# A change to a kernel

A Trainium2 kernel in Tile for eight cores. Each change is traced through the code before it is run; then its result is given, and at the end why.

## The inputs

From the reference program:

~~~python
kernel_name = 'mk_decoder_postln_d1_seqx_r8_4095b5'
~~~

The reference program's inputs, by name, type and shape, before any split over the cores:

~~~text
x: bfloat16 [64, 128, 128]
ctx_1024: bfloat16 [64, 120, 128]
L0_attn_Wq: bfloat16 [128, 128]
L0_attn_bq: bfloat16 [128]
L0_attn_Wk: bfloat16 [128, 128]
L0_attn_bk: bfloat16 [128]
L0_attn_Wv: bfloat16 [128, 128]
L0_attn_bv: bfloat16 [128]
L0_attn_Wo: bfloat16 [128, 128]
L0_attn_bo: bfloat16 [128]
L0_xattn_ln_m_g: bfloat16 [128]
L0_xattn_ln_m_b: bfloat16 [128]
L0_xattn_ln_l_g: bfloat16 [128]
L0_xattn_ln_l_b: bfloat16 [128]
L0_xattn_Wq: bfloat16 [128, 1024]
L0_xattn_Wkv: bfloat16 [128, 2048]
L0_xattn_Wout: bfloat16 [1024, 128]
L0_ffn_gate_w: bfloat16 [8, 128]
L0_ffn_w_gate: bfloat16 [8, 128, 176]
L0_ffn_w_up: bfloat16 [8, 128, 176]
L0_ffn_w_down: bfloat16 [8, 176, 128]
L0_ffn_sw_gate: bfloat16 [128, 352]
L0_ffn_sw_up: bfloat16 [128, 352]
L0_ffn_sw_down: bfloat16 [352, 128]
~~~

## The kernel

This version passes the check below. Parts that the changes do not touch are left out, as marked.

~~~python
from contextlib import nullcontext
from concourse import mybir
NB = 8
NP = NB // 2
H = 16
EPS = 1e-5
FP = mybir.dt.float32
BF = mybir.dt.bfloat16
HF = mybir.dt.float16
I32 = mybir.dt.int32
ACTF = mybir.ActivationFunctionType
ALU = mybir.AluOpType
AX = mybir.AxisListType
DEN_LO = 1e-30
DEN_HI = 1e20
def input_shard_spec():
    c = ("core_a", "core_b", "hbm")
    return {"x": (c, None, None), "ctx_1024": (c, None, None)}
def kernel(tc, ins, outs):
    nc = tc.nc
    out = outs[0]
    with (
# ... lines 23 to 26 left out
    ):
        def ps_s(name):
            return PS.tile([128, 1024], FP, name=name, tag="S")
        def ps_m(name, dt=FP):
            return PS.tile([128, 512 if dt == FP else 1024], dt, name=name, tag="mm")
        def ps_a(name, dt=FP):
            return PS.tile([128, 512 if dt == FP else 1024], dt, name=name, tag="av")
        ident = W.tile([128, 128], BF, name="ident")
        identh = W.tile([128, 128], HF, name="identh")
# ... lines 36 to 39 left out
        x_sb = P.tile([128, NB, 128], BF, name="x_sb")
        wqkvo = W.tile([128, 4, 128], BF, name="wqkvo")
        bias_in = W.tile([128, 8], BF, name="bias_in")
        bo_row = W.tile([1, 128], BF, name="bo_row")
        ctx_sb = P.tile([128, NB, 128], BF, name="ctx_sb")
        xr = ins["x"][:].rearrange("b t d -> t b d")
        cr = ins["ctx_1024"][:].rearrange("b t d -> t b d")
        nc.scalar.preload_act_table(ACTF.Softplus)
        def load_bias(eng, i, n):
            eng.dma_start(out=bias_in[:, i:i + 1], in_=ins[n][:].rearrange("(p o) -> p o", o=1))
        nc.sync.dma_start(out=x_sb[:, 0:4, :], in_=xr[:, 0:4, :])
# ... lines 51 to 55 left out
        wq_n = W.tile([128, 1024], BF, name="wq_n")
        wkv_n = W.tile([128, 2048], BF, name="wkv_n")
# ... lines 58 to 60 left out
        wout = W.tile([128, 8, 128], BF, name="wout")
        nc.sync.dma_start(out=wout[:], in_=ins["L0_xattn_Wout"][:].rearrange("(k p) d -> p k d", p=128))
        gw_n = W.tile([8, 128], BF, name="gw_n")
        nc.sync.dma_start(out=gw_n[:], in_=ins["L0_ffn_gate_w"][:, :])
        wg = W.tile([128, 1760], BF, name="wg")
        wu = W.tile([128, 1760], BF, name="wu")
        wd = W.tile([128, 14, 128], BF, name="wd")
# ... lines 68 to 78 left out
        hm = W.tile([128, 16], FP, name="hm")
# ... lines 80 to 84 left out
        m4 = W.tile([128, 4], FP, name="m4")
        nc.vector.tensor_reduce(out=m4[:], in_=hm[:].rearrange("p (g j) -> p j g", j=4), axis=AX.X, op=ALU.add)
        causal = W.tile([128, 128], BF, name="causal")
# ... lines 88 to 90 left out
        mask64 = W.tile([128, 64], BF, name="mask64")
        nc.vector.tensor_copy(out=mask64[0:64, :], in_=causal[0:64, 0:64])
        nc.vector.tensor_copy(out=mask64[64:128, :], in_=causal[64:128, 64:128])
        vs = P.tile([128, NB, H, 9], BF, name="vs")
        nc.gpsimd.memset(vs[:, :, :, 8:9], 1.0)
        for i, n in ((2, "L0_attn_bv"),):
            load_bias(nc.gpsimd, i, n)
# ... lines 98 to 100 left out
        ones_row = W.tile([1, 128], BF, name="ones_row")
        nc.vector.memset(ones_row[:], 1.0)
        ones_col = W.tile([128, 1], FP, name="ones_col")
        nc.vector.memset(ones_col[:], 1.0)
        nhalf = W.tile([128, 16], FP, name="nhalf")
        nc.vector.memset(nhalf[:], -0.5)
        eps1 = W.tile([128, 1], FP, name="eps1")
        nc.vector.memset(eps1[:], EPS)
        eps2 = W.tile([128, 1], FP, name="eps2")
        nc.vector.memset(eps2[:], EPS * EPS)
        esel = W.tile([8, 128], BF, name="esel")
# ... lines 112 to 116 left out
        def transpose(o, i, n=128):
            nc.tensor.transpose(o, i, (identh if i.dtype == HF else ident)[0:n, 0:n])
        wT = W.tile([128, 4, 128], BF, name="wT")
# ... lines 120 to 124 left out
        xT = P.tile([128, NB, 128], BF, name="xT")
        qsp = P.tile([128, NB * 128], BF, name="qsp")
        ksp = P.tile([128, NB * 128], BF, name="ksp")
        qexp = P.tile([128, 4, NB * 128], BF, name="qexp")
        ktok = P.tile([64, NB, 128], BF, name="ktok")
        def project(g):
            gs = slice(g * 4, (g + 1) * 4)
            xT_ps = ps_a("xT_ps", BF)
            for b in range(4):
                transpose(xT_ps[:, b * 128:(b + 1) * 128], x_sb[:, g * 4 + b, :])
            xTg = xT[:, gs, :].rearrange("p b t -> p (b t)")
            nc.vector.tensor_copy(out=xTg, in_=xT_ps[:, 0:512])
            cols = slice(g * 512, (g + 1) * 512)
            for i, dst in ((0, qsp), (1, ksp)):
                pp = ps_m("pp")
                nc.tensor.matmul(pp[:], lhsT=wT[:, i, :], rhs=xTg, start=True, stop=True)
                nc.scalar.activation(out=dst[:, cols], in_=pp[:], func=ACTF.Softplus, bias=bias_in[:, i:i + 1])
        def expand(p):
            c2 = slice(p * 256, (p + 1) * 256)
            for j in range(4):
                nc.vector.tensor_scalar(out=qexp[:, j, c2], in0=qsp[:, c2], scalar1=m4[:, j:j + 1], scalar2=None, op0=ALU.mult)
        def project_v(g):
            gs = slice(g * 4, (g + 1) * 4)
            vp = ps_m("vp")
            for b in range(4):
                nc.tensor.matmul(vp[:, b * 128:(b + 1) * 128], lhsT=xT[:, g * 4 + b, :], rhs=wT[:, 2, :], start=True, stop=True)
            nc.scalar.copy(out=vs[:, gs, :, 0:8], in_=vp[:].rearrange("p (b h e) -> p b h e", b=4, h=H))
            kt_ps = ps_a("kt_ps", BF)
            for b in range(4):
                transpose(kt_ps[0:64, b * 128:(b + 1) * 128], ksp[:, (g * 4 + b) * 128:(g * 4 + b) * 128 + 64])
            nc.scalar.copy(out=ktok[:, gs, :].rearrange("p b t -> p (b t)"), in_=kt_ps[0:64, 0:512])
        def bn(y, st, mv, b, rows=128):
            nc.vector.bn_stats(out=st[0:rows, b, :], in_=y)
            nc.vector.bn_aggr(out=mv[0:rows, b, :], in_=st[0:rows, b, :])
        def stat_tiles(name, n):
            return (R.tile([128, n, 6], FP, name=name + "_st", tag=name + "_st"),
                    R.tile([128, n, 2], FP, name=name + "_mv", tag=name + "_mv"))
        preload = []
        def rstd_act(mv, n, mul, add, name, rows=128):
            t = R.tile([128, n], FP, name=name + "_t", tag=name + "_t")
            r = R.tile([128, n], FP, name=name, tag=name)
            with tc.issue_after(preload[0]) if preload else nullcontext():
                nc.scalar.activation(out=t[0:rows, :], in_=mv[0:rows, :, 1], func=ACTF.Ln, scale=mul, bias=add[0:rows, :])
            nc.scalar.activation(out=r[0:rows, :], in_=t[0:rows, :], func=ACTF.Exp, scale=-0.5)
            return r
        def rstd_pow(mv, n, name):
            t = R.tile([128, n], FP, name=name + "_t", tag=name + "_t")
            r = R.tile([128, n], FP, name=name, tag=name)
            nc.gpsimd.tensor_scalar(out=t[:], in0=mv[:, :, 1], scalar1=EPS, scalar2=None, op0=ALU.add)
            nc.gpsimd.tensor_tensor(out=r[:], in0=t[:], in1=nhalf[:, 0:n], op=ALU.pow)
            return r
        def normalise(eng, o, y, mv, r, b, rows=128):
            eng.tensor_scalar(out=o, in0=y, scalar1=mv[0:rows, b, 0:1], scalar2=r[0:rows, b:b + 1], op0=ALU.subtract, op1=ALU.mult)
        kvT = P.tile([128, NB, 256], HF, name="kvT")
        nc.gpsimd.memset(kvT[:, :, 248:256], 0.0)
        x1 = P.tile([128, NB, 128], FP, name="x1")
        def self_attention(p):
            b0 = 2 * p
            pm = R.tile([128, 4, 2, 4, 64], BF, name="pm", tag="pm")
            for hh in range(2):
                s_ps = ps_s("s_ps")
                for r in range(2):
                    rg = hh * 2 + r
                    rows = slice(32 * rg, 32 * rg + 32)
                    for b in range(2):
                        for c in range(2):
                            t0 = (b0 + b) * 128 + c * 64
                            nc.tensor.matmul(
                                s_ps[64 * c:64 * c + 64, r * 512 + b * 256: r * 512 + (b + 1) * 256],
                                lhsT=ksp[rows, t0:t0 + 64], rhs=qexp[rows, :, t0:t0 + 64],
                                start=True, stop=True, tile_position=(32 * rg, 64 * c))
                nc.vector.tensor_tensor(
                    out=pm[:, hh * 2:hh * 2 + 2, :, :, :].rearrange("p r b j s -> p (r b j) s"),
                    in0=s_ps[:].rearrange("p (x s) -> p x s", s=64),
                    in1=mask64[:].unsqueeze(1).to_broadcast([128, 16, 64]), op=ALU.mult)
                yield
            kv_ps = ps_m("kv_ps")
            kvm = R.tile([128, 2, H, 9], BF, name="kvm", tag="kvm")
            for b in range(2):
                nc.tensor.matmul(kv_ps[:, b * 144:(b + 1) * 144], lhsT=ktok[:, b0 + b, :],
                                 rhs=vs[0:64, b0 + b, :, :].rearrange("p h e -> p (h e)"), start=True, stop=True)
# ... lines 206 to 211 left out
            for b in range(2):
# ... lines 213 to 215 left out
                for h in range(H):
                    for c in range(2):
                        rows = slice(64 * c, 64 * c + 64)
                        nc.tensor.matmul(o_ps[rows, b * 144 + h * 9:b * 144 + (h + 1) * 9],
                                         lhsT=pm[rows, h // 4, b, h % 4, :], rhs=vs[rows, b0 + b, h, :],
                                         start=(c == 0), stop=True, tile_position=(64 * c, 64 * c), skip_group_check=True)
                if b == 0:
                    yield
            ov = o_ps[:, 0:288].rearrange("p (x e) -> p x e", e=9)
            rd = R.tile([128, 2 * H], FP, name="rd", tag="rd")
            nc.vector.reciprocal(out=rd[:], in_=ov[:, :, 8])
            oa = R.tile([128, 2, 128], BF, name="oa", tag="oa")
# ... lines 228 to 233 left out
            oT = R.tile([128, 256], BF, name="oT", tag="oT")
# ... lines 235 to 237 left out
            for b in range(2):
                nc.tensor.matmul(a_ps[:, b * 128:(b + 1) * 128], lhsT=ones_row[:], rhs=bo_row[:], start=True, stop=False)
                nc.tensor.matmul(a_ps[:, b * 128:(b + 1) * 128], lhsT=oT[:, b * 128:(b + 1) * 128], rhs=wT[:, 3, :], start=False, stop=True)
            y1 = R.tile([128, 2, 128], FP, name="y1", tag="y1")
            nc.vector.tensor_tensor(out=y1[:], in0=a_ps[:, 0:256].rearrange("p (b d) -> p b d", b=2), in1=x_sb[:, b0:b0 + 2, :], op=ALU.add)
            st, mv = stat_tiles("a", 2)
            for b in range(2):
                bn(y1[:, b, :], st, mv, b)
            yield
            r12 = rstd_act(mv, 2, 1.0 + EPS, eps2, "r12")
            r1 = rstd_act(mv, 2, 1.0, eps1, "r1")
            xl = R.tile([128, 2, 128], HF, name="xl", tag="xl")
            for b in range(2):
                normalise(nc.vector, xl[:, b, :], y1[:, b, :], mv, r12, b)
            for b in range(2):
                normalise(nc.gpsimd, x1[:, b0 + b, :], y1[:, b, :], mv, r1, b)
            yield
            lT_ps = ps_m("lT_ps", HF)
            for b in range(2):
                transpose(lT_ps[:, b * 128:(b + 1) * 128], xl[:, b, :])
            nc.vector.tensor_scalar(
                out=kvT[:, b0:b0 + 2, 0:128], in0=lT_ps[:, 0:256].rearrange("p (b t) -> p b t", b=2),
                scalar1=bias_in[:, 5:6], scalar2=bias_in[:, 6:7], op0=ALU.mult, op1=ALU.add)
            yield
        wqT = W.tile([128, 8, 128], BF, name="wqT")
        wkT = W.tile([128, 8, 128], BF, name="wkT")
        mqk = W.tile([128, H, 128], HF, name="mqk")
        def merge_transposes(dst, src):
            t_ps = ps_m("t_ps", BF)
            for k in range(8):
                transpose(t_ps[:, k * 128:(k + 1) * 128], src[:, k * 128:(k + 1) * 128])
            nc.scalar.copy(out=dst[:].rearrange("p a b -> p (a b)"), in_=t_ps[:])
        def merge(q, dst):
            m_ps = ps_s("m_ps")
            for k in range(4):
                for o in range(2):
                    rows = slice(64 * o, 64 * o + 64)
                    nc.tensor.matmul(m_ps[:, o * 512 + k * 128: o * 512 + (k + 1) * 128],
                                     lhsT=wqT[rows, q * 4 + k, :], rhs=wkT[rows, q * 4 + k, :], start=True, stop=True)
            nc.scalar.copy(
                out=dst[:, q * 8:(q + 1) * 8, :].rearrange("p (k o) j -> p o k j", o=2),
                in_=m_ps[:].rearrange("p (o k j) -> p o k j", o=2, k=4))
        cn = P.tile([128, NB, 128], HF, name="cn")
        cst = P.tile([128, NB, 6], FP, name="cst")
        cmv = P.tile([128, NB, 2], FP, name="cmv")
        def context_norm(g, eng):
            for b in range(4 * g, 4 * g + 4):
                bn(ctx_sb[0:120, b, :], cst, cmv, b, 120)
            crs = rstd_act(cmv[:, 4 * g:4 * g + 4, :], 4, 1.0, eps1, "crs", 120)
            for b in range(4):
                normalise(eng, cn[0:120, 4 * g + b, :], ctx_sb[0:120, 4 * g + b, :], cmv[:, 4 * g:4 * g + 4, :], crs, b, 120)
        def context_transpose(g):
            cT_ps = ps_a("cT_ps", HF)
            for b in range(4):
                transpose(cT_ps[:, b * 128:b * 128 + 120], cn[0:120, g * 4 + b, :], 120)
            nc.vector.tensor_scalar(
                out=kvT[:, g * 4:(g + 1) * 4, 128:248],
                in0=cT_ps[:, 0:512].rearrange("p (b t) -> p b t", b=4)[:, :, 0:120],
                scalar1=bias_in[:, 3:4], scalar2=bias_in[:, 4:5], op0=ALU.mult, op1=ALU.add)
        NV = 3
        vbs = [P.tile([128, 2, H, 65], BF, name=f"vb{i}") for i in range(NV)]
        for v in vbs:
            nc.gpsimd.memset(v[:, :, :, 64:65], 1.0)
        rden = P.tile([128, NB, H], FP, name="rden")
        x2b = P.tile([128, NB, 128], HF, name="x2b")
        x2T = P.tile([128, NB * 128], HF, name="x2T")
        v2 = P.tile([128, NB], FP, name="v2")
        gwT = W.tile([128, 8], BF, name="gwT")
        qps = {}
        obs = {}
        y2s = {}
        def q_unit(p, j, m=mqk, dt=HF):
            if j == 0:
                qps[p] = R.tile([128, H, 2, 128], dt, name="qp", tag="qp")
            q_ps = ps_m("q_ps")
            for i in range(2):
                nc.tensor.matmul(q_ps[:, i * 256:(i + 1) * 256], lhsT=m[:, 2 * j + i, :], rhs=kvT[:, 2 * p:2 * p + 2, 0:128], start=True, stop=True)
            nc.vector.tensor_copy(out=qps[p][:, 2 * j:2 * j + 2, :, :].rearrange("p h b t -> p (h b t)"), in_=q_ps[:])
        def v_unit(bb, kt, hf):
            rows = 120 if kt else 128
            v_ps = ps_m("v_ps")
            nc.tensor.matmul(v_ps[0:rows, :], lhsT=kvT[:, bb, kt * 128:kt * 128 + rows],
                             rhs=wkv_n[:, 1024 + hf * 512: 1024 + (hf + 1) * 512], start=True, stop=True)
            nc.scalar.copy(out=vbs[bb % NV][0:rows, kt, hf * 8:(hf + 1) * 8, 0:64],
                           in_=v_ps[0:rows, :].rearrange("p (h e) -> p h e", h=8))
        def av_part(bb, hg, pT, o):
            vb = vbs[bb % NV]
            av = ps_a("av_ps")
            for h in range(4):
                for kt, rows in ((0, 128), (1, 120)):
                    nc.tensor.matmul(av[:, h * 65:(h + 1) * 65], lhsT=pT[0:rows, kt, h, :], rhs=vb[0:rows, kt, hg * 4 + h, :],
                                     start=(kt == 0), stop=(kt == 1))
            avv = av[:, 0:260].rearrange("p (h e) -> p h e", h=4)
            rd2 = rden[:, bb, hg * 4:(hg + 1) * 4]
            nc.vector.reciprocal(out=rd2, in_=avv[:, :, 64])
            nc.vector.tensor_tensor(out=o[:, hg * 4:(hg + 1) * 4, :], in0=avv[:, :, 0:64],
                                    in1=rd2.unsqueeze(2).to_broadcast([128, 4, 64]), op=ALU.mult)
        def hg_unit(bb, hg):
            p, b = bb // 2, bb % 2
            if hg == 0:
                obs[bb] = R.tile([128, H, 64], HF, name="o", tag="o")
            s_ps = ps_s("s2_ps")
            for kt in range(2):
                nc.tensor.matmul(s_ps[:, kt * 512:(kt + 1) * 512], lhsT=kvT[:, bb, kt * 128:(kt + 1) * 128],
                                 rhs=qps[p][:, hg * 4:(hg + 1) * 4, b, :], start=True, stop=True)
            pT = R.tile([128, 2, 4, 128], BF, name="pT", tag="pT", bufs=3)
            nc.scalar.activation(out=pT[:].rearrange("p k h q -> p (k h q)"), in_=s_ps[:], func=ACTF.Exp, scale=0.125)
            av_part(bb, hg, pT, obs[bb])
        def hg_slow(bb, hg):
            p, b = bb // 2, bb % 2
            if hg == 0:
                obs[bb] = R.tile([128, H, 64], BF, name="o_s", tag="o")
            s_ps = ps_s("ss_ps")
            sv = s_ps[:].rearrange("p (h k) -> p h k", h=4)
            for h in range(4):
                nc.tensor.matmul(sv[:, h, 0:248], lhsT=qps[p][:, hg * 4 + h, b, :], rhs=kvT[:, bb, 0:248], start=True, stop=True)
            mx = R.tile([128, 4], FP, name="mx_s", tag="mx_s")
            nc.vector.tensor_reduce(out=mx[:], in_=sv[:, :, 0:248], axis=AX.X, op=ALU.max)
            nc.vector.tensor_scalar(out=mx[:], in0=mx[:], scalar1=-0.125, scalar2=None, op0=ALU.mult)
            pr = R.tile([128, 4, 256], BF, name="pr_s", tag="pr_s")
            pt_ps = ps_m("pt_ps", BF)
            ptv = pt_ps[:].rearrange("p (k h q) -> p k h q", k=2, h=4)
            for h in range(4):
                nc.scalar.activation(out=pr[:, h, 0:248], in_=sv[:, h, 0:248], func=ACTF.Exp, scale=0.125, bias=mx[:, h:h + 1])
                for kt, rows in ((0, 128), (1, 120)):
                    transpose(ptv[0:rows, kt, h, :], pr[:, h, kt * 128:kt * 128 + rows])
            pT = R.tile([128, 2, 4, 128], BF, name="pT_s", tag="pT", bufs=3)
            for kt, rows in ((0, 128), (1, 120)):
                nc.vector.tensor_copy(out=pT[0:rows, kt, :, :], in_=ptv[0:rows, kt, :, :])
            av_part(bb, hg, pT, obs[bb])
        def finish(bb):
            p, b = bb // 2, bb % 2
            o = obs[bb]
            dt = o[:].dtype
            oT2_ps = ps_a("oT2_ps", dt)
            of = o[:].rearrange("p h e -> p (h e)")
            for k in range(8):
                transpose(oT2_ps[:, k * 128:(k + 1) * 128], of[:, k * 128:(k + 1) * 128])
            oT2 = R.tile([128, 8, 128], dt, name="oT2", tag="oT2")
            nc.vector.tensor_copy(out=oT2[:].rearrange("p k q -> p (k q)"), in_=oT2_ps[:])
            w_ps = ps_a("w_ps")
            for k in range(8):
                nc.tensor.matmul(w_ps[:, 0:128], lhsT=oT2[:, k, :], rhs=wout[:, k, :], start=(k == 0), stop=(k == 7))
            if b == 0:
                y2s[p] = (R.tile([128, 2, 128], FP, name="y2", tag="y2"),) + stat_tiles("b", 2)
            y2, st, mv = y2s[p]
            nc.vector.tensor_tensor(out=y2[:, b, :], in0=w_ps[:, 0:128], in1=x1[:, bb, :], op=ALU.add)
            bn(y2[:, b, :], st, mv, b)
        def norm2(p, pool_pow):
            y2, st, mv = y2s[p]
            r2 = rstd_pow(mv, 2, "r2p") if pool_pow else rstd_act(mv, 2, 1.0, eps1, "r2")
            nc.gpsimd.tensor_copy(out=v2[:, 2 * p:2 * p + 2], in_=r2[:])
            for b in range(2):
                normalise(nc.vector, x2b[:, 2 * p + b, :], y2[:, b, :], mv, r2, b)
            yield
            x2T_ps = ps_a("x2T_ps", HF)
            for b in range(2):
                transpose(x2T_ps[:, b * 128:(b + 1) * 128], x2b[:, 2 * p + b, :])
            nc.vector.tensor_copy(out=x2T[:, p * 256:(p + 1) * 256], in_=x2T_ps[:, 0:256])
            yield
        cbs = [P.tile([128, 512], BF, name=f"cb{g}") for g in range(2)]
        def router(g):
            l_ps = ps_a("l_ps")
            for b in range(4):
                nc.tensor.matmul(l_ps[:, b * 8:(b + 1) * 8], lhsT=x2T[:, (g * 4 + b) * 128:(g * 4 + b + 1) * 128], rhs=gwT[:], start=True, stop=True)
            lv = l_ps[:, 0:32].rearrange("p (b e) -> p b e", b=4)
            mx = R.tile([128, 4], FP, name="mx", tag="mx")
            nc.vector.tensor_reduce(out=mx[:], in_=lv, axis=AX.X, op=ALU.max)
            le = R.tile([128, 4, 8], FP, name="le", tag="le")
            nc.vector.tensor_tensor(out=le[:], in0=lv, in1=mx[:].unsqueeze(2).to_broadcast([128, 4, 8]), op=ALU.subtract)
            nc.scalar.activation(out=le[:], in_=le[:], func=ACTF.Exp)
            yield
            z = R.tile([128, 4], FP, name="z", tag="z")
            nc.vector.tensor_reduce(out=z[:], in_=le[:], axis=AX.X, op=ALU.add)
            nc.vector.reciprocal(out=z[:], in_=z[:])
            nc.vector.tensor_tensor(out=le[:], in0=le[:], in1=z[:].unsqueeze(2).to_broadcast([128, 4, 8]), op=ALU.mult)
            t8 = R.tile([128, 4, 8], FP, name="t8", tag="t8")
            for b in range(4):
                nc.vector.max(out=t8[:, b, :], in_=le[:, b, :])
            yield
            mk = R.tile([128, 4, 8], FP, name="mk", tag="mk")
            nc.vector.tensor_tensor(out=mk[:], in0=le[:], in1=t8[:, :, 1:2].to_broadcast([128, 4, 8]), op=ALU.is_ge)
            nc.vector.tensor_tensor(out=mk[:], in0=mk[:], in1=le[:], op=ALU.mult)
            z2 = R.tile([128, 4], FP, name="z2", tag="z2")
            nc.vector.tensor_tensor(out=z2[:], in0=t8[:, :, 0], in1=t8[:, :, 1], op=ALU.add)
            nc.vector.tensor_scalar(out=z2[:], in0=z2[:], scalar1=1e-20, scalar2=None, op0=ALU.add)
            nc.vector.reciprocal(out=z2[:], in_=z2[:])
            nc.vector.tensor_scalar(out=z2[:], in0=z2[:], scalar1=2.5, scalar2=None, op0=ALU.mult)
            cw = R.tile([128, 4, 8], BF, name="cw", tag="cw")
            nc.vector.tensor_tensor(out=cw[:], in0=mk[:], in1=z2[:].unsqueeze(2).to_broadcast([128, 4, 8]), op=ALU.mult)
            yield
            cT_ps2 = ps_a("cT_ps2", BF)
            for b in range(4):
                transpose(cT_ps2[0:8, b * 128:(b + 1) * 128], cw[:, b, :])
            cT = R.tile([8, 512], BF, name="cT", tag="cT")
            nc.vector.tensor_copy(out=cT[:], in_=cT_ps2[0:8, 0:512])
            yield
            cb_ps = ps_a("cb_ps")
            nc.tensor.matmul(cb_ps[:], lhsT=esel[:], rhs=cT[:], start=True, stop=True)
            nc.vector.tensor_copy(out=cbs[g][:], in_=cb_ps[:])
            yield
        outv = out[:].rearrange("b t d -> (b t d)").rearrange("(r q p f) -> q p r f", r=8, q=NP, p=128)
        pieces = [(128, 2), (96, 1)] + [(128, 2)] * 5 + [(128, 1)]
        hTs = {}
        mines = [P.tile([128, 256], BF, name=f"mine{p}") for p in range(NP)]
        def wcol(w, blk, m):
            if blk < 3:
                return w[:, blk * 128: blk * 128 + m]
            return w[:, 352:1760].rearrange("d (p j) -> d j p", j=11)[:, blk - 3, :]
        def ffn_up(g):
            cols = slice(g * 512, (g + 1) * 512)
            hT = R.tile([128, 14, 512], BF, name="hT", tag="hT")
            hTs[g] = hT
            blk = 0
            for m, n in pieces:
                g_ps = ps_s("g_ps")
                for k in range(n):
                    nc.tensor.matmul(g_ps[0:m, k * 512:(k + 1) * 512], lhsT=wcol(wg, blk + k, m), rhs=x2T[:, cols], start=True, stop=True)
                sg = R.tile([128, 2, 512], BF, name="sg", tag="sg", bufs=4)
                nc.scalar.activation(out=sg[0:m, 0:n, :].rearrange("p k t -> p (k t)"), in_=g_ps[0:m, 0:n * 512], func=ACTF.Silu)
                if blk >= 3:
                    eng = nc.gpsimd if blk in (3, 7, 11) else nc.vector
                    eng.tensor_tensor(out=sg[0:m, 0:n, :], in0=sg[0:m, 0:n, :], in1=cbs[g][:].unsqueeze(1).to_broadcast([128, n, 512]), op=ALU.mult)
                for k in range(n):
                    u_ps = ps_m("u_ps") if k == 0 else ps_a("u_ps2")
                    nc.tensor.matmul(u_ps[0:m, :], lhsT=wcol(wu, blk + k, m), rhs=x2T[:, cols], start=True, stop=True)
                    nc.vector.tensor_tensor(out=hT[0:m, blk + k, :], in0=u_ps[0:m, :], in1=sg[0:m, k, :], op=ALU.mult)
                blk += n
                yield
        def ffn_down(p):
            g, c0 = p // 2, (p % 2) * 256
            f_ps = ps_a("f_ps")
            st, mv = stat_tiles("f", 2)
            for j in range(2):
                o = f_ps[:, j * 128:(j + 1) * 128]
                tok = x2T[:, p * 256:(p + 1) * 256].rearrange("d (t j) -> d j t", j=2)[:, j, :]
                nc.tensor.matmul(o, lhsT=tok, rhs=identh[:], start=True, stop=False)
                for k in range(14):
                    rows = 96 if k == 2 else 128
                    nc.tensor.matmul(o, lhsT=hTs[g][0:rows, k, c0:c0 + 256].rearrange("f (t j) -> f j t", j=2)[:, j, :], rhs=wd[0:rows, k, :],
                                     start=False, stop=(k == 13))
            for j in range(2):
                bn(f_ps[:, j * 128:(j + 1) * 128], st, mv, j)
            r3 = rstd_pow(mv, 2, "r3")
            for j in range(2):
                normalise(nc.vector, mines[p][:, j * 128:(j + 1) * 128], f_ps[:, j * 128:(j + 1) * 128], mv, r3, j)
        def send(p):
            ev = P.tile([128, 8, 256], BF, name=f"ev{p}")
            with tc.collective(replica_groups=[list(range(8))], shared_outs=[ev[:]], sems=1) as cc:
                (recv,) = cc.sems
                cc.remote_dma_broadcast_einops(ev[:], mines[p][:], remote_sem=recv, repeat="R p f -> S p R f")
                cc.wait_inc(recv, 16, acquire=[ev[:]])
            for i in range(2):
                eng = nc.sync if i == 0 else nc.scalar
                eng.dma_start(out=outv[p, :, 4 * i:4 * i + 4, :], in_=ev[:, 4 * i:4 * i + 4, :])
        def run(*gens):
            gens = list(gens)
            while gens:
                for gen in list(gens):
                    try:
                        next(gen)
                    except StopIteration:
                        gens.remove(gen)
        def step(gen):
            return lambda: next(gen, None)
        AS = 9
        project(0)
        expand(0)
        a0 = self_attention(0)
        a1 = self_attention(1)
        next(a0)
        next(a0)
        project_v(0)
        expand(1)
        next(a0)
        next(a0)
        project(1)
        next(a0)
        preload.append(tc.keep_in_program_order(nc.scalar.preload_act_table_set("natural_log_exp_and_others")).ins)
        merge_transposes(wqT, wq_n)
        next(a0)
        merge_transposes(wkT, wkv_n)
        next(a0)
        merge(0, mqk)
        merge(1, mqk)
        context_norm(0, nc.gpsimd)
        next(a0)
        next(a1)
        next(a0)
        next(a1)
        context_transpose(0)
        for j in range(8):
            q_unit(0, j)
            if j < 4:
                v_unit(0, j // 2, j % 2)
            next(a1, None)
        gw_ps = ps_m("gw_ps", BF)
        nc.tensor.transpose(gw_ps[:, 0:8], gw_n[:], ident[0:8, 0:8])
        nc.vector.tensor_copy(out=gwT[:], in_=gw_ps[:, 0:8])
        a2, a3 = self_attention(2), self_attention(3)
        n20, n21 = norm2(0, False), norm2(1, False)
        n22, n23 = norm2(2, False), norm2(3, True)
        rt0, rt1 = router(0), router(1)
        side = {bb: [] for bb in range(8)}
        side[0] = [lambda: project_v(1), lambda: expand(2)] + [step(a2)] * 4 + [lambda: context_norm(1, nc.gpsimd)]
        side[1] = [(lambda j=j: q_unit(1, j)) for j in range(8)]
        side[2] = [step(n20)] * 2 + [step(a2)] * 6 + [lambda: context_transpose(1), lambda: expand(3)]
        side[3] = [(lambda j=j: q_unit(2, j)) for j in range(8)] + [step(a3)] * 3
        side[4] = [step(n21)] * 2 + [step(a3)] * 7 + [step(rt0)] * 2
        side[5] = [(lambda j=j: q_unit(3, j)) for j in range(8)] + [step(rt0)] * 4
        side[6] = [step(n22)] * 3
        for bb in range(8):
            s = side[bb]
            if bb < 7:
                vq = [(lambda k=k, bb=bb: v_unit(bb + 1, k // 2, k % 2)) for k in range(4)]
            else:
                vq = []
            for hg in range(4):
                hg_unit(bb, hg)
                if hg == 0 and bb:
                    finish(bb - 1)
                if hg < len(vq):
                    vq[hg]()
                for f in s[len(s) * hg // 4: len(s) * (hg + 1) // 4]:
                    f()
        finish(7)
        def tail():
            yield from n22
            yield from n23
            yield from check()
            yield from rt1
        cnt = R.tile([128, 1], FP, name="cnt", tag="cnt")
        okd = R.tile([128, NB * H], FP, name="okd", tag="okd")
        rall = rden[:].rearrange("p b h -> p (b h)")
        def check():
            ok1 = R.tile([128, NB * H], FP, name="ok1", tag="ok1")
            nc.vector.tensor_scalar(out=ok1[:], in0=rall, scalar1=DEN_LO, scalar2=None, op0=ALU.is_ge)
            nc.vector.tensor_scalar(out=okd[:], in0=rall, scalar1=DEN_HI, scalar2=None, op0=ALU.is_le)
            nc.vector.tensor_tensor(out=okd[:], in0=okd[:], in1=ok1[:], op=ALU.mult)
            yield
            okv = R.tile([128, NB], FP, name="okv", tag="okv")
            nc.vector.tensor_scalar(out=okv[:], in0=v2[:], scalar1=1e-18, scalar2=None, op0=ALU.is_ge)
            nc.vector.tensor_tensor(out=okd[:, 0:NB], in0=okd[:, 0:NB], in1=okv[:], op=ALU.mult)
            nc.vector.tensor_reduce(out=cnt[:], in_=okd[:], axis=AX.X, op=ALU.add)
            yield
            c_ps = ps_a("c_ps")
            nc.tensor.matmul(c_ps[0:1, 0:1], lhsT=cnt[:], rhs=ones_col[:], start=True, stop=True)
            flag = R.tile([1, 1], I32, name="flag", tag="flag")
            nc.vector.tensor_copy(out=flag[:], in_=c_ps[0:1, 0:1])
            flags.append(flag)
            yield
        flags = []
        run(ffn_up(0), tail())
# ... lines 591 to 593 left out
        with tc.If(n_ok < 128 * NB * H):
            preload.clear()
            mb = R.tile([128, H, 128], BF, name="mb", tag="mb", bufs=1)
            for q in range(2):
                merge(q, mb)
            for p in range(NP):
                for j in range(8):
                    q_unit(p, j, mb, BF)
                for b in range(2):
                    for k in range(4):
                        v_unit(2 * p + b, k // 2, k % 2)
                    for hg in range(4):
                        hg_slow(2 * p + b, hg)
                    finish(2 * p + b)
                run(norm2(p, False))
# ... lines 609 to 621 left out
~~~

## The check

Each version is built for the chip and then run in the instruction-level simulator with its race detector on. The run must end, and the outputs must be finite and agree with the reference within bounds. A version can fail by a data race, a semaphore race, a deadlock, NaN or inf, wrong values, a read of memory that it has not written, or a refusal by the build. The simulator fills memory that was never written with NaN and refuses most reads of bytes that still belong to an earlier tile. Tile gives a tile its slot at its first write; tiles of one tag take their slots in the order in which the code first writes them, while other ready work may be reordered; a deadlock over slots is found when the kernel is built.

## Change 1, to the kernel above

~~~diff
--- before.py
+++ after.py
@@ -91,6 +91,9 @@
         mask64 = W.tile([128, 64], BF, name="mask64")
         nc.vector.tensor_copy(out=mask64[0:64, :], in_=causal[0:64, 0:64])
         nc.vector.tensor_copy(out=mask64[64:128, :], in_=causal[64:128, 64:128])
+        negmask = W.tile([128, 8, 64], BF, name="negmask")
+        nc.vector.tensor_scalar(out=negmask[:], in0=mask64[:].unsqueeze(1).to_broadcast([128, 8, 64]), scalar1=3e38, scalar2=-3e38,
+                                op0=ALU.mult, op1=ALU.add)
         vs = P.tile([128, NB, H, 9], BF, name="vs")
         nc.gpsimd.memset(vs[:, :, :, 8:9], 1.0)
         for i, n in ((2, "L0_attn_bv"),):
@@ -182,27 +185,33 @@
             b0 = 2 * p
             pm = R.tile([128, 4, 2, 4, 64], BF, name="pm", tag="pm")
             for hh in range(2):
+                on_act = hh == 1
                 s_ps = ps_s("s_ps")
                 for r in range(2):
                     rg = hh * 2 + r
                     rows = slice(32 * rg, 32 * rg + 32)
+                    if on_act:
+                        nc.tensor.matmul(s_ps[:, r * 512:(r + 1) * 512], lhsT=ident[:], rhs=negmask[:].rearrange("p a s -> p (a s)"), start=True, stop=False,
+                                         skip_group_check=True)
                     for b in range(2):
                         for c in range(2):
                             t0 = (b0 + b) * 128 + c * 64
                             nc.tensor.matmul(
                                 s_ps[64 * c:64 * c + 64, r * 512 + b * 256: r * 512 + (b + 1) * 256],
                                 lhsT=ksp[rows, t0:t0 + 64], rhs=qexp[rows, :, t0:t0 + 64],
-                                start=True, stop=True, tile_position=(32 * rg, 64 * c))
-                nc.vector.tensor_tensor(
-                    out=pm[:, hh * 2:hh * 2 + 2, :, :, :].rearrange("p r b j s -> p (r b j) s"),
-                    in0=s_ps[:].rearrange("p (x s) -> p x s", s=64),
-                    in1=mask64[:].unsqueeze(1).to_broadcast([128, 16, 64]), op=ALU.mult)
-                yield
-            kv_ps = ps_m("kv_ps")
+                                start=not on_act, stop=True, tile_position=(32 * rg, 64 * c), skip_group_check=on_act)
+                pmv = pm[:, hh * 2:hh * 2 + 2, :, :, :].rearrange("p r b j s -> p (r b j) s")
+                if on_act:
+                    nc.scalar.activation(out=pmv, in_=s_ps[:].rearrange("p (x s) -> p x s", s=64), func=ACTF.Relu)
+                    kv_ps = ps_m("kv_ps")
+                    for b in range(2):
+                        nc.tensor.matmul(kv_ps[:, b * 144:(b + 1) * 144], lhsT=ktok[:, b0 + b, :],
+                                         rhs=vs[0:64, b0 + b, :, :].rearrange("p h e -> p (h e)"), start=True, stop=True)
+                else:
+                    nc.vector.tensor_tensor(out=pmv, in0=s_ps[:].rearrange("p (x s) -> p x s", s=64),
+                                            in1=mask64[:].unsqueeze(1).to_broadcast([128, 16, 64]), op=ALU.mult)
+                yield
             kvm = R.tile([128, 2, H, 9], BF, name="kvm", tag="kvm")
-            for b in range(2):
-                nc.tensor.matmul(kv_ps[:, b * 144:(b + 1) * 144], lhsT=ktok[:, b0 + b, :],
-                                 rhs=vs[0:64, b0 + b, :, :].rearrange("p h e -> p (h e)"), start=True, stop=True)
             for b in range(2):
                 nc.vector.tensor_tensor(
                     out=kvm[:, b, :, :], in0=kv_ps[:, b * 144:(b + 1) * 144].rearrange("p (h e) -> p h e", h=H),
@@ -219,8 +228,7 @@
                         nc.tensor.matmul(o_ps[rows, b * 144 + h * 9:b * 144 + (h + 1) * 9],
                                          lhsT=pm[rows, h // 4, b, h % 4, :], rhs=vs[rows, b0 + b, h, :],
                                          start=(c == 0), stop=True, tile_position=(64 * c, 64 * c), skip_group_check=True)
-                if b == 0:
-                    yield
+            yield
             ov = o_ps[:, 0:288].rearrange("p (x e) -> p x e", e=9)
             rd = R.tile([128, 2 * H], FP, name="rd", tag="rd")
             nc.vector.reciprocal(out=rd[:], in_=ov[:, :, 8])
@@ -238,27 +246,30 @@
             for b in range(2):
                 nc.tensor.matmul(a_ps[:, b * 128:(b + 1) * 128], lhsT=ones_row[:], rhs=bo_row[:], start=True, stop=False)
                 nc.tensor.matmul(a_ps[:, b * 128:(b + 1) * 128], lhsT=oT[:, b * 128:(b + 1) * 128], rhs=wT[:, 3, :], start=False, stop=True)
+            yield
             y1 = R.tile([128, 2, 128], FP, name="y1", tag="y1")
             nc.vector.tensor_tensor(out=y1[:], in0=a_ps[:, 0:256].rearrange("p (b d) -> p b d", b=2), in1=x_sb[:, b0:b0 + 2, :], op=ALU.add)
             st, mv = stat_tiles("a", 2)
             for b in range(2):
-                bn(y1[:, b, :], st, mv, b)
-            yield
+                nc.vector.bn_stats(out=st[:, b, :], in_=y1[:, b, :])
+            for b in range(2):
+                nc.vector.bn_aggr(out=mv[:, b, :], in_=st[:, b, :])
             r12 = rstd_act(mv, 2, 1.0 + EPS, eps2, "r12")
+            yield
+            xl = R.tile([128, 2, 128], HF, name="xl", tag="xl")
+            for b in range(2):
+                normalise(nc.vector, xl[:, b, :], y1[:, b, :], mv, r12, b)
             r1 = rstd_act(mv, 2, 1.0, eps1, "r1")
-            xl = R.tile([128, 2, 128], HF, name="xl", tag="xl")
-            for b in range(2):
-                normalise(nc.vector, xl[:, b, :], y1[:, b, :], mv, r12, b)
             for b in range(2):
                 normalise(nc.gpsimd, x1[:, b0 + b, :], y1[:, b, :], mv, r1, b)
             yield
             lT_ps = ps_m("lT_ps", HF)
             for b in range(2):
                 transpose(lT_ps[:, b * 128:(b + 1) * 128], xl[:, b, :])
+            yield
             nc.vector.tensor_scalar(
                 out=kvT[:, b0:b0 + 2, 0:128], in0=lT_ps[:, 0:256].rearrange("p (b t) -> p b t", b=2),
                 scalar1=bias_in[:, 5:6], scalar2=bias_in[:, 6:7], op0=ALU.mult, op1=ALU.add)
-            yield
         wqT = W.tile([128, 8, 128], BF, name="wqT")
         wkT = W.tile([128, 8, 128], BF, name="wkT")
         mqk = W.tile([128, H, 128], HF, name="mqk")
@@ -280,9 +291,10 @@
         cn = P.tile([128, NB, 128], HF, name="cn")
         cst = P.tile([128, NB, 6], FP, name="cst")
         cmv = P.tile([128, NB, 2], FP, name="cmv")
-        def context_norm(g, eng):
+        def context_stats(g):
             for b in range(4 * g, 4 * g + 4):
                 bn(ctx_sb[0:120, b, :], cst, cmv, b, 120)
+        def context_norm(g, eng):
             crs = rstd_act(cmv[:, 4 * g:4 * g + 4, :], 4, 1.0, eps1, "crs", 120)
             for b in range(4):
                 normalise(eng, cn[0:120, 4 * g + b, :], ctx_sb[0:120, 4 * g + b, :], cmv[:, 4 * g:4 * g + 4, :], crs, b, 120)
@@ -312,12 +324,15 @@
             q_ps = ps_m("q_ps")
             for i in range(2):
                 nc.tensor.matmul(q_ps[:, i * 256:(i + 1) * 256], lhsT=m[:, 2 * j + i, :], rhs=kvT[:, 2 * p:2 * p + 2, 0:128], start=True, stop=True)
+            yield
             nc.vector.tensor_copy(out=qps[p][:, 2 * j:2 * j + 2, :, :].rearrange("p h b t -> p (h b t)"), in_=q_ps[:])
-        def v_unit(bb, kt, hf):
+        def v_unit(bb, k):
+            kt, hf = k // 2, k % 2
             rows = 120 if kt else 128
             v_ps = ps_m("v_ps")
             nc.tensor.matmul(v_ps[0:rows, :], lhsT=kvT[:, bb, kt * 128:kt * 128 + rows],
                              rhs=wkv_n[:, 1024 + hf * 512: 1024 + (hf + 1) * 512], start=True, stop=True)
+            yield
             nc.scalar.copy(out=vbs[bb % NV][0:rows, kt, hf * 8:(hf + 1) * 8, 0:64],
                            in_=v_ps[0:rows, :].rearrange("p (h e) -> p h e", h=8))
         def av_part(bb, hg, pT, o):
@@ -332,7 +347,9 @@
             nc.vector.reciprocal(out=rd2, in_=avv[:, :, 64])
             nc.vector.tensor_tensor(out=o[:, hg * 4:(hg + 1) * 4, :], in0=avv[:, :, 0:64],
                                     in1=rd2.unsqueeze(2).to_broadcast([128, 4, 64]), op=ALU.mult)
-        def hg_unit(bb, hg):
+        pts = {}
+        def score(n):
+            bb, hg = n // 4, n % 4
             p, b = bb // 2, bb % 2
             if hg == 0:
                 obs[bb] = R.tile([128, H, 64], HF, name="o", tag="o")
@@ -340,9 +357,8 @@
             for kt in range(2):
                 nc.tensor.matmul(s_ps[:, kt * 512:(kt + 1) * 512], lhsT=kvT[:, bb, kt * 128:(kt + 1) * 128],
                                  rhs=qps[p][:, hg * 4:(hg + 1) * 4, b, :], start=True, stop=True)
-            pT = R.tile([128, 2, 4, 128], BF, name="pT", tag="pT", bufs=3)
-            nc.scalar.activation(out=pT[:].rearrange("p k h q -> p (k h q)"), in_=s_ps[:], func=ACTF.Exp, scale=0.125)
-            av_part(bb, hg, pT, obs[bb])
+            pts[n] = R.tile([128, 2, 4, 128], BF, name="pT", tag="pT", bufs=3)
+            nc.scalar.activation(out=pts[n][:].rearrange("p k h q -> p (k h q)"), in_=s_ps[:], func=ACTF.Exp, scale=0.125)
         def hg_slow(bb, hg):
             p, b = bb // 2, bb % 2
             if hg == 0:
@@ -365,6 +381,7 @@
             for kt, rows in ((0, 128), (1, 120)):
                 nc.vector.tensor_copy(out=pT[0:rows, kt, :, :], in_=ptv[0:rows, kt, :, :])
             av_part(bb, hg, pT, obs[bb])
+        slow = []
         def finish(bb):
             p, b = bb // 2, bb % 2
             o = obs[bb]
@@ -373,16 +390,22 @@
             of = o[:].rearrange("p h e -> p (h e)")
             for k in range(8):
                 transpose(oT2_ps[:, k * 128:(k + 1) * 128], of[:, k * 128:(k + 1) * 128])
+            yield
             oT2 = R.tile([128, 8, 128], dt, name="oT2", tag="oT2")
             nc.vector.tensor_copy(out=oT2[:].rearrange("p k q -> p (k q)"), in_=oT2_ps[:])
+            yield
             w_ps = ps_a("w_ps")
             for k in range(8):
                 nc.tensor.matmul(w_ps[:, 0:128], lhsT=oT2[:, k, :], rhs=wout[:, k, :], start=(k == 0), stop=(k == 7))
+            yield
             if b == 0:
                 y2s[p] = (R.tile([128, 2, 128], FP, name="y2", tag="y2"),) + stat_tiles("b", 2)
             y2, st, mv = y2s[p]
             nc.vector.tensor_tensor(out=y2[:, b, :], in0=w_ps[:, 0:128], in1=x1[:, bb, :], op=ALU.add)
             bn(y2[:, b, :], st, mv, b)
+            if b == 1:
+                yield
+                yield from norm2(p, not slow and p == NP - 1)
         def norm2(p, pool_pow):
             y2, st, mv = y2s[p]
             r2 = rstd_pow(mv, 2, "r2p") if pool_pow else rstd_act(mv, 2, 1.0, eps1, "r2")
@@ -393,6 +416,7 @@
             x2T_ps = ps_a("x2T_ps", HF)
             for b in range(2):
                 transpose(x2T_ps[:, b * 128:(b + 1) * 128], x2b[:, 2 * p + b, :])
+            yield
             nc.vector.tensor_copy(out=x2T[:, p * 256:(p + 1) * 256], in_=x2T_ps[:, 0:256])
             yield
         cbs = [P.tile([128, 512], BF, name=f"cb{g}") for g in range(2)]
@@ -448,21 +472,27 @@
             cols = slice(g * 512, (g + 1) * 512)
             hT = R.tile([128, 14, 512], BF, name="hT", tag="hT")
             hTs[g] = hT
-            blk = 0
-            for m, n in pieces:
-                g_ps = ps_s("g_ps")
-                for k in range(n):
-                    nc.tensor.matmul(g_ps[0:m, k * 512:(k + 1) * 512], lhsT=wcol(wg, blk + k, m), rhs=x2T[:, cols], start=True, stop=True)
-                sg = R.tile([128, 2, 512], BF, name="sg", tag="sg", bufs=4)
-                nc.scalar.activation(out=sg[0:m, 0:n, :].rearrange("p k t -> p (k t)"), in_=g_ps[0:m, 0:n * 512], func=ACTF.Silu)
-                if blk >= 3:
-                    eng = nc.gpsimd if blk in (3, 7, 11) else nc.vector
-                    eng.tensor_tensor(out=sg[0:m, 0:n, :], in0=sg[0:m, 0:n, :], in1=cbs[g][:].unsqueeze(1).to_broadcast([128, n, 512]), op=ALU.mult)
-                for k in range(n):
-                    u_ps = ps_m("u_ps") if k == 0 else ps_a("u_ps2")
-                    nc.tensor.matmul(u_ps[0:m, :], lhsT=wcol(wu, blk + k, m), rhs=x2T[:, cols], start=True, stop=True)
-                    nc.vector.tensor_tensor(out=hT[0:m, blk + k, :], in0=u_ps[0:m, :], in1=sg[0:m, k, :], op=ALU.mult)
-                blk += n
+            blks = [0, 2, 3, 5, 7, 9, 11, 13]
+            sgs = {}
+            for i in range(len(pieces) + 2):
+                if i < len(pieces):
+                    blk, (m, n) = blks[i], pieces[i]
+                    g_ps = ps_s("g_ps")
+                    for k in range(n):
+                        nc.tensor.matmul(g_ps[0:m, k * 512:(k + 1) * 512], lhsT=wcol(wg, blk + k, m), rhs=x2T[:, cols], start=True, stop=True)
+                    sg = R.tile([128, 2, 512], BF, name="sg", tag="sg", bufs=4)
+                    sgs[i] = sg
+                    nc.scalar.activation(out=sg[0:m, 0:n, :].rearrange("p k t -> p (k t)"), in_=g_ps[0:m, 0:n * 512], func=ACTF.Silu)
+                    if blk >= 3:
+                        eng = nc.gpsimd if blk in (3, 7, 11) else nc.vector
+                        eng.tensor_tensor(out=sg[0:m, 0:n, :], in0=sg[0:m, 0:n, :], in1=cbs[g][:].unsqueeze(1).to_broadcast([128, n, 512]), op=ALU.mult)
+                if i >= 2:
+                    blk, (m, n) = blks[i - 2], pieces[i - 2]
+                    sg = sgs[i - 2]
+                    for k in range(n):
+                        u_ps = ps_m("u_ps") if k == 0 else ps_a("u_ps2")
+                        nc.tensor.matmul(u_ps[0:m, :], lhsT=wcol(wu, blk + k, m), rhs=x2T[:, cols], start=True, stop=True)
+                        nc.vector.tensor_tensor(out=hT[0:m, blk + k, :], in0=u_ps[0:m, :], in1=sg[0:m, k, :], op=ALU.mult)
                 yield
         def ffn_down(p):
             g, c0 = p // 2, (p % 2) * 256
@@ -494,83 +524,88 @@
             gens = list(gens)
             while gens:
                 for gen in list(gens):
-                    try:
-                        next(gen)
-                    except StopIteration:
+                    if next(gen, gens) is gens:
                         gens.remove(gen)
-        def step(gen):
-            return lambda: next(gen, None)
-        AS = 9
+        def seq(*gens):
+            for gen in gens:
+                yield from gen
+        def wait(n):
+            for _ in range(n):
+                yield
+        def call(f, *args):
+            f(*args)
+            yield
+        def spaced(gen, n):
+            for _ in gen:
+                for _ in range(n):
+                    yield
+        def q_stream(p):
+            for j in range(8):
+                yield from q_unit(p, j)
+                yield
+        def v_stream(bb):
+            for k in range(4):
+                yield from v_unit(bb, k)
+                yield
+        def projections(g):
+            project(g)
+            yield
+            expand(2 * g)
+            yield
+            project_v(g)
+            yield
+            expand(2 * g + 1)
+        def gate_weights():
+            gw_ps = ps_m("gw_ps", BF)
+            nc.tensor.transpose(gw_ps[:, 0:8], gw_n[:], ident[0:8, 0:8])
+            nc.vector.tensor_copy(out=gwT[:], in_=gw_ps[:, 0:8])
+            yield
+        a0, a1, a2, a3 = (self_attention(p) for p in range(NP))
         project(0)
         expand(0)
-        a0 = self_attention(0)
-        a1 = self_attention(1)
-        next(a0)
         next(a0)
         project_v(0)
+        next(a0)
+        project(1)
+        preload.append(tc.keep_in_program_order(nc.scalar.preload_act_table_set("natural_log_exp_and_others")).ins)
         expand(1)
         next(a0)
         next(a0)
-        project(1)
-        next(a0)
-        preload.append(tc.keep_in_program_order(nc.scalar.preload_act_table_set("natural_log_exp_and_others")).ins)
-        merge_transposes(wqT, wq_n)
-        next(a0)
-        merge_transposes(wkT, wkv_n)
-        next(a0)
-        merge(0, mqk)
-        merge(1, mqk)
-        context_norm(0, nc.gpsimd)
-        next(a0)
-        next(a1)
-        next(a0)
-        next(a1)
-        context_transpose(0)
-        for j in range(8):
-            q_unit(0, j)
-            if j < 4:
-                v_unit(0, j // 2, j % 2)
-            next(a1, None)
-        gw_ps = ps_m("gw_ps", BF)
-        nc.tensor.transpose(gw_ps[:, 0:8], gw_n[:], ident[0:8, 0:8])
-        nc.vector.tensor_copy(out=gwT[:], in_=gw_ps[:, 0:8])
-        a2, a3 = self_attention(2), self_attention(3)
-        n20, n21 = norm2(0, False), norm2(1, False)
-        n22, n23 = norm2(2, False), norm2(3, True)
-        rt0, rt1 = router(0), router(1)
-        side = {bb: [] for bb in range(8)}
-        side[0] = [lambda: project_v(1), lambda: expand(2)] + [step(a2)] * 4 + [lambda: context_norm(1, nc.gpsimd)]
-        side[1] = [(lambda j=j: q_unit(1, j)) for j in range(8)]
-        side[2] = [step(n20)] * 2 + [step(a2)] * 6 + [lambda: context_transpose(1), lambda: expand(3)]
-        side[3] = [(lambda j=j: q_unit(2, j)) for j in range(8)] + [step(a3)] * 3
-        side[4] = [step(n21)] * 2 + [step(a3)] * 7 + [step(rt0)] * 2
-        side[5] = [(lambda j=j: q_unit(3, j)) for j in range(8)] + [step(rt0)] * 4
-        side[6] = [step(n22)] * 3
-        for bb in range(8):
-            s = side[bb]
-            if bb < 7:
-                vq = [(lambda k=k, bb=bb: v_unit(bb + 1, k // 2, k % 2)) for k in range(4)]
-            else:
-                vq = []
-            for hg in range(4):
-                hg_unit(bb, hg)
-                if hg == 0 and bb:
-                    finish(bb - 1)
-                if hg < len(vq):
-                    vq[hg]()
-                for f in s[len(s) * hg // 4: len(s) * (hg + 1) // 4]:
-                    f()
-        finish(7)
-        def tail():
-            yield from n22
-            yield from n23
-            yield from check()
-            yield from rt1
-        cnt = R.tile([128, 1], FP, name="cnt", tag="cnt")
-        okd = R.tile([128, NB * H], FP, name="okd", tag="okd")
-        rall = rden[:].rearrange("p b h -> p (b h)")
+        run(a0,
+            seq(call(merge_transposes, wqT, wq_n), call(merge_transposes, wkT, wkv_n), call(merge, 0, mqk), call(merge, 1, mqk)),
+            seq(call(context_stats, 0), call(context_norm, 0, nc.gpsimd), wait(2), call(context_transpose, 0)),
+            seq(wait(3), a1))
+        run(q_stream(0), v_stream(0), gate_weights())
+        def attention():
+            score(0)
+            yield
+            for n in range(4 * NB):
+                if n + 1 < 4 * NB:
+                    score(n + 1)
+                yield
+                av_part(n // 4, n % 4, pts[n], obs[n // 4])
+                if n % 4 == 3:
+                    live.append(finish(n // 4))
+                    if n // 4 == 3:
+                        live.append(seq(wait(12), router(0)))
+                yield
+        live = [
+            seq(*(seq(q_stream(p), wait(0)) for p in range(1, NP))),
+            seq(wait(1), *(v_stream(bb) for bb in range(1, NB))),
+            seq(call(project_v, 1), call(expand, 2), call(context_stats, 1), call(context_norm, 1, nc.gpsimd), a2, call(context_transpose, 1),
+                wait(1), call(expand, 3), a3),
+        ]
+        main = attention()
+        while next(main, live) is not live:
+            for gen in list(live):
+                if next(gen, live) is live:
+                    live.remove(gen)
+        rest = list(live)
+        flags = []
         def check():
+            rall = rden[:].rearrange("p b h -> p (b h)")
             ok1 = R.tile([128, NB * H], FP, name="ok1", tag="ok1")
+            okd = R.tile([128, NB * H], FP, name="okd", tag="okd")
             nc.vector.tensor_scalar(out=ok1[:], in0=rall, scalar1=DEN_LO, scalar2=None, op0=ALU.is_ge)
             nc.vector.tensor_scalar(out=okd[:], in0=rall, scalar1=DEN_HI, scalar2=None, op0=ALU.is_le)
             nc.vector.tensor_tensor(out=okd[:], in0=okd[:], in1=ok1[:], op=ALU.mult)
@@ -578,6 +613,7 @@
             okv = R.tile([128, NB], FP, name="okv", tag="okv")
             nc.vector.tensor_scalar(out=okv[:], in0=v2[:], scalar1=1e-18, scalar2=None, op0=ALU.is_ge)
             nc.vector.tensor_tensor(out=okd[:, 0:NB], in0=okd[:, 0:NB], in1=okv[:], op=ALU.mult)
+            cnt = R.tile([128, 1], FP, name="cnt", tag="cnt")
             nc.vector.tensor_reduce(out=cnt[:], in_=okd[:], axis=AX.X, op=ALU.add)
             yield
             c_ps = ps_a("c_ps")
@@ -586,26 +622,25 @@
             nc.vector.tensor_copy(out=flag[:], in_=c_ps[0:1, 0:1])
             flags.append(flag)
             yield
-        flags = []
-        run(ffn_up(0), tail())
+        run(seq(*rest, check(), router(1)), ffn_up(0))
         ffn_down(0)
         ffn_down(1)
         n_ok = nc.values_load(flags[0][0:1, 0:1], min_val=0, max_val=128 * NB * H)
         with tc.If(n_ok < 128 * NB * H):
             preload.clear()
+            slow.append(True)
             mb = R.tile([128, H, 128], BF, name="mb", tag="mb", bufs=1)
             for q in range(2):
                 merge(q, mb)
             for p in range(NP):
                 for j in range(8):
-                    q_unit(p, j, mb, BF)
+                    run(q_unit(p, j, mb, BF))
                 for b in range(2):
                     for k in range(4):
-                        v_unit(2 * p + b, k // 2, k % 2)
+                        run(v_unit(2 * p + b, k))
                     for hg in range(4):
                         hg_slow(2 * p + b, hg)
-                    finish(2 * p + b)
-                run(norm2(p, False))
+                    run(finish(2 * p + b))
             run(router(0))
             run(router(1))
             run(ffn_up(0))
~~~

### Trace

1. The hunks, in order.
 - `negmask`: a new [128, 8, 64] BF tile, 1024 bytes a partition, written by VectorE.
 - `self_attention`: for `hh == 1` an identity matmul seeds both banks of `s_ps`, the score matmuls use start=False, ScalarE Relu replaces the mask multiply, and `kv_ps` moves up. Yields move around `o_ps`, `a_ps`, `lT_ps`. `bn` is split and `r1` comes later.
 - `context_norm` loses its statistics to `context_stats`.
 - `q_unit`, `v_unit` and `finish` become generators. `hg_unit` splits into `score` plus `av_part`. `finish` ends with `norm2` for odd `bb`.
 - `ffn_up` delays its up half by two trips.
 - A new driver replaces `side`, `check` makes its own tiles, and the fallback uses `run`.

2. Is `negmask` finite and right? It is mask*3e38 - 3e38 in fp32. Mask 1 gives exactly 0. Mask 0 gives -3e38, inside the range of fp32 and of bf16. `ident` has one 1 in each column, so the seed is one finite term plus zeros. Adding a score leaves about -3e38, and Relu makes 0. An allowed score is a sum of products of softplus values times a head mask, so it is not negative and Relu keeps it. The result is rounded to BF as before. The values agree.

3. Do the accumulate bits hold? Each bank r of `s_ps` gets a 512-column, 128-partition start=True matmul, which by the Trainium skill's PSUM page clears and then sets the bits for the whole bank. The four score matmuls (b, c) then cover columns b*256..b*256+255 on partitions 64c..64c+63 with start=False: 2*256 columns by 2*64 partitions, every element added once. No other start=True falls in that bank while the tile lives.

4. Can the row tiles collide? The seed uses all 128 array rows. The scores of bank 0 use rows 64..95 and those of bank 1 rows 96..127. The same page warns about different row tiles of one tiling mode in one bank and quadrant. Here the seed occupies the very rows the score tile needs, and it is a full-array matmul rather than another small row tile. The score tiles of r=0 and r=1 stay in different banks. The TensorE page says matmuls start and complete in program order. This is the riskiest hardware point, but the stated hazard does not match it.

5. Operands of the moved `kv_ps`: `ktok` and `vs` must be written by a0's second `next`. `project_v(0)` stands between the first and second `next(a0)`. For a1, `expand(1)` and `project_v(0)` precede `run`. For a2, `project_v(1)` and `expand(2)` are steps 0 and 1 of its stream. `ScalarE` reading PSUM and writing SBUF is legal, and Relu is in every table set.

6. Yields of `self_attention` (partly left out). The seven printed yields are two for hh, then one each after `o_ps`, `a_ps`, `r12`, `x1` and `lT_ps`. The old `AS = 9` against six printed ones points to three hidden, so ten now, with the `kvT` write in the eleventh resume. `seq` and `run` both exhaust the generator, so a0 and a1 finish before `q_stream(0)` whatever the count.

7. Does the third live stream write `kvT` in time? Let step s be one main resume followed by one resume of each live generator. Steps 0 to 3 are `project_v`, `expand(2)`, `context_stats(1)` and `context_norm`. Steps 4 to 13 are a2's yields. Step 14 writes `kvT` 4:6 and runs `context_transpose(1)`; step 15 waits; step 16 is `expand(3)`; steps 17 to 26 are a3; step 27 writes `kvT` 6:8. Readers: `q_stream` takes 16 steps per p, so p=2 starts at 16 and p=3 at 32. `v_stream` for bb starts at 1+8(bb-1): bb=4 at 25, bb=6 at 41. `score(n)` is at 2n-1: n=16 at 31, n=24 at 47. Every read is later; the tightest is 16 against 14.

8. `qps`: `score(8)` at step 15 runs before the live resume that copies j=7, but it reads heads 0..3, from j=0 and 1, copied at steps 1 and 3. Head group 3 is read at step 21. p=2 copies j=0 at 17 after `score(7)` at 13; p=3 begins its copies at 33 after `score(15)` at 29. Nothing is overwritten early.

9. `vbs` with NV=3: the last copy for bb is at step 8bb and `av_part(4bb)` at 8bb+2. For bb=1 that is 8 against 10; for bb=7, 56 against 58. The slot's next writer, bb+3, starts its copies at 8bb+18, after the last read at 8bb+8. Both directions close.

10. Slots. `pT` holds n and n+1 of three. `sg` holds i, i-1 and i-2 of four. `q_ps`, `v_ps`, `lT_ps`, `kv_ps`, `oT2_ps` and `w_ps` now live across a yield; the pool sizes are left out. Each reader depends on its own tile and on tiles first written earlier, never on a later tile of that tag, so a waiting writer cannot block the release. `obs[bb+1]` is created early but first written in `av_part`, after `finish(bb)` has traced its transposes.

11. `finish`, `norm2` and `router`: `finish(3)` joins at step 32 and copies `x2T` in its seventh resume, step 38. `router(0)` starts after `wait(12)`, step 44, and ends before 64, so `cbs[0]` exists for `ffn_up(0)`. `finish(7)` joins at 64 and remains in `rest`, which `seq` exhausts before `check` reads `v2` and `router(1)` reads `x2T`. `norm2(3)` still takes the pow form, since `slow` is empty then.

12. `ffn_up`: `blks` 0,2,3,5,7,9,11,13 match the running sum of n over `pieces`, ending at 14. Ten trips cover up indices 0..7, so all of `hT` that `ffn_down` reads is written. In the fallback, `run` exhausts each generator and `finish` of odd bb includes `norm2`.

13. Weighing: no missing writer, overwritten slot or slot cycle appears. The riskiest new access is the early `kvT` read of `q_stream(2)`, closed by a2 completing at step 14 in `a2, call(context_transpose, 1)`. What stays open is how the simulator views the full-array seed under row-tiled accumulation. The forecast is a pass.

Verdict before the run: it passes the check (chance of passing: 82 in 100).

### Result

The version passed the check.

## Why change 1 passed

A near version read memory that it had not written, or went out of bounds:

~~~text
concourse.bass_interp.WorkerFailure: Worker process crashed during simulation: 1 (exit code 1), 2 (exit code 1), 3 (exit code 1), 4 (exit code 1), 5 (exit code 1), 6 (exit code 1), 7 (exit code 1), 8 (exit code 1)
Worker 1 raised RuntimeError: Attempt to read data for sbuf tensor ktok_194 (id: 37) accessed memory that's uninitialized
(The other workers' errors are in this exception's `raised`, and on stderr.)
~~~

From that version to this one:

~~~diff
--- before.py
+++ after.py
@@ -204,11 +204,11 @@
                 if on_act:
                     nc.scalar.activation(out=pmv, in_=s_ps[:].rearrange("p (x s) -> p x s", s=64), func=ACTF.Relu)
-                else:
-                    nc.vector.tensor_tensor(out=pmv, in0=s_ps[:].rearrange("p (x s) -> p x s", s=64),
-                                            in1=mask64[:].unsqueeze(1).to_broadcast([128, 16, 64]), op=ALU.mult)
                     kv_ps = ps_m("kv_ps")
                     for b in range(2):
                         nc.tensor.matmul(kv_ps[:, b * 144:(b + 1) * 144], lhsT=ktok[:, b0 + b, :],
                                          rhs=vs[0:64, b0 + b, :, :].rearrange("p h e -> p (h e)"), start=True, stop=True)
+                else:
+                    nc.vector.tensor_tensor(out=pmv, in0=s_ps[:].rearrange("p (x s) -> p x s", s=64),
+                                            in1=mask64[:].unsqueeze(1).to_broadcast([128, 16, 64]), op=ALU.mult)
                 yield
             kvm = R.tile([128, 2, H, 9], BF, name="kvm", tag="kvm")
~~~

The place most easily broken is the moved `kv_ps` block, which reads `ktok` and `vs`. In the printed code only `project_v` writes `ktok` and columns 0:8 of `vs`. The driver traces `project(0)`, `expand(0)`, `next(a0)`, `project_v(0)`, `next(a0)`. In the passing version the block stands under `if on_act:`, so it is traced with hh = 1, in the second resume of `a0`, just after `project_v(0)`.

The near version puts the same lines under `else:`, hh = 0. They are then traced in the first resume, before any instruction has written `ktok`. The simulator says so: "sbuf tensor ktok_194 (id: 37) accessed memory that's uninitialized". `a1` would have escaped, since `project_v(0)` precedes its first resume, and `a2` and `a3` follow `project_v(1)`. So `a0` is the reader.

The deciding rule comes from the code's trace order and from the message: Tile tracks a read against the writes traced before it, so a writer traced later cannot feed it. Before the change the block followed both yields of the hh loop, hence came in the third resume. What the near version would compute on a chip is not run.

The trace in hindsight. The forecast was right. Step 5 decided it: "`project_v(0)` stands between the first and second `next(a0)`". The near version keeps that driver order but reads `ktok` in the first of those two resumes, ahead of the writer.

The schedule recounts: kvT 4:6 at 14 before the read at 16, `vbs` copies at 8bb before 8bb+2, `x2T` at 38, ten trips of `ffn_up`.

Step 13 ranked the `kvT` read of `q_stream(2)` as riskiest. It comes two steps after its writer, while the `ktok` read sits in the very next resume after its writer.

Step 6 inferred three hidden yields from `AS = 9`; step 8 takes two `qp` slots, which are not printed, and step 10 argues without the pool sizes, which are left out. The pass settles that the simulator accepts the seed matmul; step 4's row-tile question on a chip stays open.

To carry over. When a block moves between branches or across a `yield` in a generator-driven Tile kernel, find the resume in which each new position is traced and check that the writer of every operand is traced before that position, for the first generator above all.
